# Graph network forward pass with edge, attention and MLP stages

A Trainium2 kernel in raw Bass, and a series of changes to it. Each change is traced through the code, then its result is given.

The kernel runs as a chain of stages; `stage_edges` walks 25 destination blocks of 125 nodes, and in each block a window of edge pairs, 250 edges at a time. Per pair the sync engine loads `ea`, ACT scales it into `f_hilo` and `f_low`, DVE forms the remainder and the one-hot tiles `dst_hot` and `src_hot`, and the tensor engine computes `mlp` in PSUM bank 7. ACT and DVE split the rectified `mlp` into `r_hi` and `r_lo`, while the tensor engine accumulates counts in banks 0 to 6; it then adds to `esum` in bank 6. At the end of a block ACT and DVE copy the sums to `a_out` and `e_out`, DVE derives `m_out`, and Pool stores them to DRAM. Semaphores order the engines, several with starting counts that the tensor engine adds so that the first pass does not wait for an earlier one.

## The inputs

The reference program's inputs, by name, type and shape:

~~~text
x: float32 [3125, 256]
src: int32 [50000]
dst: int32 [50000]
edge_attr_64: float32 [50000, 64]
L0_gnn_W1: float32 [256, 256]
L0_gnn_b1: float32 [256]
L0_gnn_W2: float32 [256, 256]
L0_gnn_b2: float32 [256]
L0_gnn_W3: float32 [256, 256]
L0_gnn_b3: float32 [256]
L1_gnn_Wv: float32 [256, 256]
L1_gnn_bv: float32 [256]
L1_gnn_wq: float32 [256]
L1_gnn_bq: float32 []
L1_gnn_wk: float32 [256]
L1_gnn_bk: float32 []
L2_gnn_eps: float32 []
L2_gnn_ee_w1: float32 [64, 256]
L2_gnn_ee_b1: float32 [256]
L2_gnn_ee_w2: float32 [256, 256]
L2_gnn_ee_b2: float32 [256]
L2_gnn_w1: float32 [256, 1024]
L2_gnn_b1: float32 [1024]
L2_gnn_g1: float32 [1024]
L2_gnn_be1: float32 [1024]
L2_gnn_w2: float32 [1024, 1024]
L2_gnn_b2: float32 [1024]
L2_gnn_g2: float32 [1024]
L2_gnn_be2: float32 [1024]
L2_gnn_w3: float32 [1024, 256]
L2_gnn_b3: float32 [256]
L2_gnn_bn_g: float32 [256]
L2_gnn_bn_b: float32 [256]
L3_gnn_W1: float32 [256, 256]
L3_gnn_a1_src: float32 [256]
L3_gnn_a1_dst: float32 [256]
L3_gnn_b1: float32 [256]
L3_gnn_W2: float32 [256, 256]
L3_gnn_a2_src: float32 [256]
L3_gnn_a2_dst: float32 [256]
L3_gnn_b2: float32 [256]
~~~

## The kernel

This version passes the check below. Parts that the changes do not touch are left out, as marked.

~~~python
import numpy as np
from contextlib import ExitStack
import concourse.bass as bass
from concourse import mybir
F32 = mybir.dt.float32
F16 = mybir.dt.float16
BF16 = mybir.dt.bfloat16
I32 = mybir.dt.int32
ALU = mybir.AluOpType
ACT = mybir.ActivationFunctionType
AX = mybir.AxisListType
N, D, E, EDIM, HID = 3125, 256, 50000, 64, 1024
P = 125
NB = N // P
NPAIR = E // (2 * P)
PAD = 128
LO = 2048.0
BIG = 1e30
LN_EPS = 1e-5
SLOPE = 0.2
GB = 5
NG = NB // GB
CENTER = 1562
TAKEN = []
class Core:
    pass
def sb_of(nc, ctx):
    return lambda name, shape, dt: ctx.enter_context(nc.sbuf_tensor(name, shape, dt))
def sem_of(nc, ctx):
    def sem(name):
        TAKEN.append(nc.alloc_semaphore(name))
        return TAKEN[-1]
    return sem
def recycle(nc):
    nc.clear_and_free_semaphores(TAKEN)
    TAKEN.clear()
    nc.all_engine_barrier()
def row_bcast(vec, parts, n):
    return bass.AP(vec.tensor, vec.offset, [[0, parts], [1, n]])
def stage_windows(nc, k, dst):
    with ExitStack() as ctx:
        sb, sem = sb_of(nc, ctx), sem_of(nc, ctx)
        H = NPAIR // 2
# ... lines 44 to 58 left out
        with nc.Block() as block:
            @block.sync
            def _(sp):
                sp.dma_start(pairs_i[:], dst.rearrange("(p a e) -> p a e", a=2, e=2 * P)).then_inc(s_in, 16)
                sp.wait_ge(s_win, 1)
                sp.dma_start(k.windows_dram, lohi_i[:]).then_inc(s_out, 16)
                sp.wait_ge(s_out, 16)
                sp.dma_start(k.windows[:], k.windows_dram.rearrange("b s -> (b s)")[None, :]).then_inc(s_out, 16)
                sp.wait_ge(s_out, 32)
            @block.gpsimd
            def _(pool):
                pool.memset(k.src_iota[:], 9999.0)
                pool.drain()
                pool.iota(k.src_iota[:, :, 0:P], pattern=[[P, NB], [1, P]], base=-CENTER, channel_multiplier=0,
                          allow_small_or_imprecise_dtypes=True)
                pool.iota(k.dst_iota[:], pattern=[[1, P]], base=0, channel_multiplier=0,
                          allow_small_or_imprecise_dtypes=True)
                pool.iota(blk_lo[:], pattern=[[0, 1]], base=0, channel_multiplier=P,
                          allow_small_or_imprecise_dtypes=True)
                pool.iota(blk_hi[:], pattern=[[0, 1]], base=P, channel_multiplier=P,
                          allow_small_or_imprecise_dtypes=True)
                pool.iota(pair_id[:], pattern=[[1, 2], [2, H]], base=1, channel_multiplier=0,
                          allow_small_or_imprecise_dtypes=True)
                pool.memset(k.ident[:], 0.0)
                pool.drain()
                pool.affine_select(out=k.ident[:], in_=k.ident[:], compare_op=ALU.not_equal, fill=1.0, base=0,
                                   pattern=[[-1, 128]], channel_multiplier=1)
                pool.drain().then_inc(s_tab, 1)
            @block.vector
            def _(dve):
                dve.memset(ones[:], 1.0)
                dve.wait_ge(s_in, 16)
                dve.tensor_copy(pairs[:], pairs_i[:])
                dve.drain()
                dve.tensor_reduce(ext[:, 0:2], pairs[:], AX.X, ALU.min)
                dve.tensor_reduce(ext[:, 2:4], pairs[:], AX.X, ALU.max)
                dve.wait_ge(s_tab, 1)
                dve.tensor_copy(k.ident16[:], k.ident[0:P, 0:P])
                dve.drain()
                for s in range(4):
                    dve.tensor_scalar(diag[:, s, :], k.ident[0:H, 0:H], ext[:, s:s + 1], None, ALU.mult)
                dve.drain().then_inc(s_diag, 1)
                dve.wait_ge(s_row, 1)
                dve.tensor_scalar(meets[:], rows[:, 2:4, :], blk_lo[:, 0:1], None, ALU.is_ge)
                dve.drain()
                dve.scalar_tensor_tensor(meets[:], rows[:, 0:2, :], blk_hi[:, 0:1], meets[:], ALU.is_lt, ALU.mult)
                dve.drain()
                dve.scalar_tensor_tensor(cand[:, 0], pair_id[:], float(NPAIR + 1), meets[:], ALU.subtract, ALU.mult)
                dve.tensor_tensor(cand[:, 1], pair_id[:], meets[:], ALU.mult)
                dve.drain()
                dve.tensor_reduce(lohi[:, 0:1], cand[:, 0], AX.XY, ALU.min)
                dve.tensor_reduce(lohi[:, 1:2], cand[:, 1], AX.XY, ALU.max)
                dve.drain()
                dve.tensor_scalar(lohi[:, 0:1], lohi[:, 0:1], float(NPAIR), float(NPAIR - 1), ALU.add, ALU.min)
                dve.drain()
                dve.scalar_tensor_tensor(lohi[:, 1:2], lohi[:, 0:1], 1.0, lohi[:, 1:2], ALU.add, ALU.max)
                dve.drain()
                dve.tensor_copy(lohi_i[:], lohi[:])
                dve.drain().then_inc(s_win, 1)
            @block.tensor
            def _(pe):
                pe.wait_ge(s_diag, 1)
                for s in range(4):
                    mm = pe.matmul(rows[:, s, :], ones[:, :], diag[:, s, :], start=(s == 0), stop=True,
                                   skip_group_check=True)
                mm.then_inc(s_row, 1)
def stage_edges(nc, k, srcT, dstT, eaT, ee_w1, ee_b1):
    SCALE = 16.0
    B_HI, B_LO = EDIM, 96
    with ExitStack() as ctx:
        sb, sem = sb_of(nc, ctx), sem_of(nc, ctx)
        ids_i = sb("ids_i", [P, 2, 2 * NPAIR], I32)
        src_f = sb("src_f", [P, 2 * NPAIR], F32)
        dst_f = sb("dst_f", [P, 2 * NPAIR], F32)
        dst_blk = sb("dst_blk", [P, P], F16)
        src_hot = sb("src_hot", [P, 2, NB, PAD], F16)
        dst_hot = sb("dst_hot", [P, 2, P], F16)
        sum_hot = sb("sum_hot", [P, 2, P], F16)
        ea = sb("ea", [128, 2, P], F32)
        f_hilo = sb("f_hilo", [128, 2, P], F16)
        f_low = sb("f_low", [B_LO + 1, 2, P], F16)
        w_in = sb("w_in_e", [128, 2, D], F32)
        w_hi = sb("w_hi_e", [128, D], F16)
        w_low = sb("w_low_e", [128, D], F16)
        r_hi = sb("r_hi", [P, 2, D + 1], F16)
        r_lo = sb("r_lo", [P, 2, D], F16)
        zero = sb("zero_e", [P, 512], F16)
        a_out = sb("a_out", [128, N], F16)
        m_out = sb("m_out", [128, N], BF16)
        e_out = sb("e_out", [P, D], F32)
        s_ids, s_w, s_set, s_store, s_mstore = (sem(x) for x in ("e_ids", "e_w", "e_set", "e_store", "e_mstore"))
        s_ea, s_fhi, s_flo, s_mlp, s_rhi, s_rlo, s_hot, s_acc, s_evac, s_free, s_masks, s_mfree = (sem(x) for x in (
            "e_ea", "e_fhi", "e_flo", "e_mlp", "e_rhi", "e_rlo", "e_hot", "e_acc", "e_evac", "e_free", "e_masks",
            "e_mfree"))
        s_used = [sem("e_used0"), sem("e_used1")]
        s_sumhot = sem("e_sumhot")
        s_seen = sem("e_seen")
        mlp = k.ps[0:P, 7, :].rearrange("p (i f) -> p i f", i=2)
        esum = k.ps[0:P, 6, 128:128 + D + 1]
        def chunk(c):
            return k.ps[:, c // 4, (c % 4) * P:(c % 4 + 1) * P]
        def window(eng, b):
            at2 = b * 2
            lo_at = k.windows[0:1, at2:at2 + 1] if isinstance(b, int) else k.windows[0:1, bass.ds(at2, 1)]
            hi_at = k.windows[0:1, at2 + 1:at2 + 2] if isinstance(b, int) else k.windows[0:1, bass.ds(at2 + 1, 1)]
            lo = eng.value_load(lo_at, min_val=0, max_val=NPAIR - 1)
            hi = eng.value_load(hi_at, min_val=1, max_val=NPAIR)
            return lo, hi
        def dram(t, b):
            return t[b] if isinstance(b, int) else t[bass.ds(b, 1)].rearrange("a p n -> (a p) n")
        with nc.Block() as block:
            @block.sync
            def _(sp):
                sp.dma_start(ids_i[:, 0], srcT).then_inc(s_ids, 16)
                sp.dma_start(ids_i[:, 1], dstT).then_inc(s_ids, 16)
                for half in range(2):
                    sp.dma_start(w_in[half * EDIM:(half + 1) * EDIM, 0, :], ee_w1).then_inc(s_w, 16)
                sp.wait_ge(s_set, 1)
                for row in (B_HI, B_LO):
                    sp.dma_start(w_in[row:row + 1, 1, :], ee_b1[None, :]).then_inc(s_w, 16)
                done = sp.alloc_register("sp_pairs")
                sp.reg_mov(done, 0)
                with sp.Fori(0, NB) as b:
                    lo, hi = window(sp, b)
                    with sp.Fori(lo, hi) as j:
                        t = sp.snap(done)
                        sp.wait_ge(s_flo, t + 1)
                        sp.wait_ge(s_fhi, t * 2 + 2)
                        for half in range(2):
                            sp.dma_start(ea[half * EDIM:(half + 1) * EDIM].rearrange("p i e -> p (i e)"),
                                         eaT[:, bass.ds(j * (2 * P), 2 * P)]).then_inc(s_ea, 16)
                        sp.reg_add(done, done, 1)
            @block.gpsimd
            def _(pool):
                with pool.Fori(0, NB) as b:
                    pool.wait_ge(s_evac, b * 2 + 4)
                    pool.sem_inc(s_seen, 1)
                    pool.dma_start(dram(k.a_dram, b), a_out[:]).then_inc(s_store, 16)
                    pool.dma_start(dram(k.e_dram, b), e_out[:]).then_inc(s_store, 16)
                    pool.wait_ge(s_store, b * 32 + 32)
                    pool.sem_inc(s_free, 1)
                    pool.wait_ge(s_masks, b + 1)
                    pool.sem_inc(s_seen, 1)
                    pool.dma_start(dram(k.m_dram, b), m_out[:]).then_inc(s_mstore, 16)
                    pool.wait_ge(s_mstore, b * 16 + 16)
                    pool.sem_inc(s_mfree, 1)
            @block.vector
            def _(dve):
                dve.memset(w_in[EDIM:128, 1, :], 0.0)
                dve.drain().then_inc(s_set, 1)
                dve.memset(zero[:], 0.0)
                dve.memset(r_hi[:, :, D:D + 1], 1.0)
                dve.memset(f_low[B_HI:B_LO], 1.0)
                dve.memset(f_low[B_LO:B_LO + 1], 1.0 / LO)
                dve.tensor_scalar(dst_blk[:], k.dst_iota[0:P], float(-CENTER), None, ALU.add)
                dve.wait_ge(s_ids, 32)
                dve.tensor_scalar(src_f[:], ids_i[:, 0], float(-CENTER), None, ALU.add)
                dve.tensor_scalar(dst_f[:], ids_i[:, 1], float(-CENTER), None, ALU.add)
                dve.wait_ge(s_w, 64)
                dve.tensor_copy(w_hi[:], w_in[:, 0, :])
                dve.tensor_scalar(w_in[EDIM:128, 1, :], w_in[EDIM:128, 1, :], SCALE, None, ALU.mult)
                dve.drain()
                dve.tensor_tensor(w_in[0:EDIM, 0, :], w_in[0:EDIM, 0, :], w_hi[0:EDIM], ALU.subtract)
                dve.tensor_copy(w_low[EDIM:128], w_in[EDIM:128, 1, :])
                dve.drain()
                dve.tensor_scalar(w_low[0:EDIM], w_in[0:EDIM, 0, :], LO, None, ALU.mult)
                dve.tensor_tensor(w_in[B_LO:B_LO + 1, 1, :], w_in[B_LO:B_LO + 1, 1, :], w_low[B_LO:B_LO + 1], ALU.subtract)
                dve.drain()
                dve.tensor_scalar(w_low[B_LO:B_LO + 1], w_in[B_LO:B_LO + 1, 1, :], LO, None, ALU.mult)
                dve.drain().then_inc(s_set, 1)
                done = dve.alloc_register("dve_pairs")
                dve.reg_mov(done, 0)
                def masks(b):
                    dve.wait_ge(s_evac, b * 2 + 4)
                    dve.wait_ge(s_mfree, b + 1)
                    dve.tensor_scalar(m_out[:], a_out[:], 0.0, -BIG, ALU.is_equal, ALU.mult)
                    dve.drain().then_inc(s_masks, 1)
                def body(b, first=False):
                    lo, hi = window(dve, b)
                    with dve.Fori(lo, hi) as j:
                        t = dve.snap(done)
                        dve.wait_ge(s_fhi, t * 2 + 4)
                        dve.scalar_tensor_tensor(f_hilo[EDIM:128], ea[EDIM:128], SCALE, f_hilo[EDIM:128], ALU.mult,
                                                 ALU.subtract).then_inc(s_flo, 1)
                        for i in range(2):
                            dve.wait_ge(s_used[i], t + 1)
                            dve.wait_ge(s_sumhot, t + 1)
                            dve.tensor_scalar(dst_hot[:, i, :], dst_blk[:], dst_f[:, bass.ds(j * 2 + i, 1)], None, ALU.is_equal)
                            dve.tensor_scalar(src_hot[:, i], k.src_iota[0:P], src_f[:, bass.ds(j * 2 + i, 1)], None,
                                              ALU.is_equal).then_inc(s_hot, 1)
                        dve.wait_ge(s_rhi, t + 1)
                        dve.scalar_tensor_tensor(r_lo[:], mlp[:], 0.0, r_hi[:, :, 0:D], ALU.max,
                                                 ALU.subtract).then_inc(s_rlo, 1)
                        dve.reg_add(done, done, 1)
                    dve.tensor_scalar(dst_blk[:], dst_blk[:], float(P), None, ALU.add)
                    if not first:
                        masks(b - 1)
                    dve.wait_ge(s_free, b + 1)
                    t = dve.snap(done)
                    dve.wait_ge(s_acc, t * 2 + 2)
                    dve.tensor_copy(a_out[:, 16 * P:24 * P].rearrange("p (k n) -> p k n", k=2), k.ps[:, 4:6, 0:4 * P])
                    dve.tensor_copy(a_out[:, 24 * P:], chunk(24))
                    dve.tensor_copy(col(k.deg, b), esum[:, D:D + 1])
                    dve.tensor_scalar(e_out[:], esum[:, 0:D], 1.0 / SCALE, None, ALU.mult)
                    dve.drain().then_inc(s_evac, 1)
                body(0, first=True)
                with dve.Fori(1, NB) as b:
                    body(b)
                masks(NB - 1)
            @block.scalar
            def _(act):
                act.preload_act_table(ACT.Relu)
                act.wait_ge(s_set, 2)
                done = act.alloc_register("act_pairs")
                act.reg_mov(done, 0)
                def body(b, first=False):
                    lo, hi = window(act, b)
                    with act.Fori(lo, hi) as j:
                        t = act.snap(done)
                        act.wait_ge(s_ea, t * 32 + 32)
                        act.wait_ge(s_mlp, t * 2 + 2)
                        act.activation(f_hilo[:], ea[:], ACT.Copy, scale=SCALE).then_inc(s_fhi, 1)
                        act.activation(f_low[0:EDIM], ea[0:EDIM], ACT.Copy, scale=SCALE / LO).then_inc(s_fhi, 1)
                        act.wait_ge(s_acc, t * 2 + 2)
                        act.wait_ge(s_mlp, t * 2 + 4)
                        act.activation(r_hi[:, :, 0:D], mlp[:], ACT.Relu).then_inc(s_rhi, 1)
                        act.wait_ge(s_hot, t * 2 + 2)
                        act.copy(sum_hot[:], dst_hot[:]).then_inc(s_sumhot, 1)
                        act.reg_add(done, done, 1)
                    if not first:
                        act.wait_ge(s_masks, b)
                    act.wait_ge(s_free, b + 1)
                    t = act.snap(done)
                    act.wait_ge(s_acc, t * 2 + 2)
                    act.copy(a_out[:, 0:16 * P].rearrange("p (k n) -> p k n", k=4), k.ps[:, 0:4, 0:4 * P])
                    act.drain().then_inc(s_evac, 1)
                body(0, first=True)
                with act.Fori(1, NB) as b:
                    body(b)
            @block.tensor
            def _(pe):
                pe.sem_inc(s_mlp, 2)
                pe.sem_inc(s_acc, 2)
                pe.sem_inc(s_evac, 2)
                pe.sem_inc(s_flo, 1)
                pe.sem_inc(s_sumhot, 1)
                pe.sem_inc(s_fhi, 2)
                pe.sem_inc(s_free, 1)
                pe.sem_inc(s_mfree, 1)
                pe.sem_inc(s_used[0], 1)
                pe.sem_inc(s_used[1], 1)
                pe.wait_ge(s_set, 2)
                done = pe.alloc_register("pe_pairs")
                pe.reg_mov(done, 0)
                with pe.Fori(0, NB) as b:
                    lo, hi = window(pe, b)
                    pe.wait_ge(s_evac, b * 2 + 2)
                    for bank in range(7):
                        pe.matmul(k.ps[:, bank, :], zero[:, 0:128], zero[:], start=True, stop=True,
                                  skip_group_check=True)
                    with pe.Fori(lo, hi) as j:
                        t = pe.snap(done)
                        pe.wait_ge(s_flo, t + 2)
                        for i in range(2):
                            pe.matmul(mlp[:, i], f_hilo[:, i, :], w_hi[:], start=True, stop=False,
                                      skip_group_check=True)
                            pe.matmul(mlp[:, i], f_low[:, i, :], w_low[0:B_LO + 1], start=False, stop=True,
                                      skip_group_check=True).then_inc(s_mlp, 1)
                        for i in range(2):
                            pe.wait_ge(s_hot, t * 2 + (i + 1))
                            for c in range(NB):
                                mm = pe.matmul(chunk(c), src_hot[:, i, c, :], dst_hot[:, i, :], start=False, stop=False,
                                               skip_group_check=True)
                            mm.then_inc(s_used[i], 1)
                        pe.wait_ge(s_rlo, t + 1)
                        pe.wait_ge(s_sumhot, t + 2)
                        for i in range(2):
                            pe.matmul(esum, sum_hot[:, i, :], r_hi[:, i, :], start=False, stop=False,
                                      skip_group_check=True)
                            pe.matmul(esum[:, 0:D], sum_hot[:, i, :], r_lo[:, i, :], start=False, stop=False,
                                      skip_group_check=True).then_inc(s_acc, 1)
                        pe.reg_add(done, done, 1)
def in_steps(eng, step, tail):
    for i in range(GB):
        step(i, i)
    with eng.Fori(1, NG) as it:
        for i in range(GB):
            step(it * GB + i, i)
    for i in range(tail):
        step(NB + i, i)
def at(s, lag, first=0):
    return not isinstance(s, int) or first <= s - lag < NB
def slot(s, lag, i):
    return (i - lag) % GB
BANK3 = (0, 1, 0, 1, 2)
def split(dve, hi, lo, x2048):
    dve.tensor_scalar(hi, x2048, 1.0 / LO, None, ALU.mult)
    dve.drain()
    return dve.scalar_tensor_tensor(lo, hi, -LO, x2048, ALU.mult, ALU.add)
def stage_first_split(nc, k, x, parts):
    with ExitStack() as ctx:
# ... lines 360 to 362 left out
        with nc.Block() as block:
            @block.sync
            def _(sp):
                sp.dma_start(k.xs[:], x.rearrange("(b p) d -> p b d", p=P)).then_inc(s_x, 16)
            @block.scalar
            def _(act):
                act.wait_ge(s_deg, 1)
                act.activation(k.dinv[:], k.deg1[:], ACT.Sqrt).then_inc(s_root, 1)
            @block.vector
            def _(dve):
                dve.tensor_scalar(k.deg1[:], k.deg[:], 1.0, None, ALU.add).then_inc(s_deg, 1)
                dve.wait_ge(s_root, 1)
                dve.reciprocal(k.dinv[:], k.dinv[:])
                dve.drain()
                dve.tensor_scalar(k.dinv_lo[:], k.dinv[:], LO, None, ALU.mult)
                dve.wait_ge(s_x, 16)
                dve.drain()
                with dve.Fori(0, NB) as b:
                    dve.tensor_scalar(g[:, 0, :], k.xs[:, bass.ds(b, 1), :].rearrange("p a d -> p (a d)"),
                                      k.dinv_lo[:, bass.ds(b, 1)], None, ALU.mult)
                    dve.drain()
                    out = parts[:, bass.ds(b, 1), :].rearrange("p a d -> p (a d)")
                    split(dve, out[:, 0:D], out[:, D:2 * D], g[:, 0, :])
                    dve.drain()
def blk(t, b):
    if isinstance(b, int):
        return t[:, b, :]
    return t[:, bass.ds(b, 1), :].rearrange("p a n -> p (a n)")
def col(t, b):
    return t[:, b:b + 1] if isinstance(b, int) else t[:, bass.ds(b, 1)]
def stage_aggregate(nc, k, name, parts, finish, w, bias, out_parts=None, rb1=None, eps=None):
    gin = finish == "gin"
    with ExitStack() as ctx:
        sb0, sem0 = sb_of(nc, ctx), sem_of(nc, ctx)
        sb = lambda n, s, d: sb0(f"{name}_{n}", s, d)
        sem = lambda n: sem0(f"{name}_{n}")
        a_ring = sb("a_ring", [128, GB, N], F16)
        wt = sb("w", [128, 2, D], F32)
        brow = sb("bias", [P, D], F32)
# ... lines 402 to 420 left out
        with nc.Block() as block:
            @block.sync
            def _(sp):
                sp.dma_start(wt[:], w.rearrange("(h p) n -> p h n", h=2)).then_inc(s_w, 16)
                sp.dma_start(brow[:], row_bcast(bias, P, D)).then_inc(s_w, 16)
                if gin:
                    sp.dma_start(rb1row[:], row_bcast(rb1, P, D)).then_inc(s_w, 16)
                    sp.dma_start(eps1[:], row_bcast(eps, P, 1)).then_inc(s_w, 16)
                for i in range(GB):
                    sp.dma_start(a_ring[:, i, :], k.a_dram[i]).then_inc(s_a[i], 16)
                    if gin:
                        sp.dma_start(e_in[:, i, :], k.e_dram[i]).then_inc(s_e[i], 16)
                with sp.Fori(1, NG) as it:
                    for i in range(GB):
                        b = it * GB + i
                        sp.wait_ge(s_agg, it * GB + (i - GB + 1))
                        sp.dma_start(a_ring[:, i, :], k.a_dram[bass.ds(b, 1)].rearrange("a p n -> (a p) n")).then_inc(s_a[i], 16)
                        if gin:
                            sp.wait_ge(s_er, it * GB + (i - GB + 1))
                            sp.dma_start(e_in[:, i, :], k.e_dram[bass.ds(b, 1)].rearrange("a p n -> (a p) n")).then_inc(s_e[i], 16)
            @block.tensor
            def _(pe):
                pe.wait_ge(s_w, 16 * nw)
                def step(s, i, it=None):
                    if at(s, 0):
                        pe.wait_ge(s_a[i], 16 if it is None else it * 16 + 16)
                        bank = BANK3[i]
                        for c in range(NB):
                            pe.matmul(k.ps[0:P, bank, :], a_ring[0:P, i, c * P:(c + 1) * P], parts[:, c, :],
                                      start=(c == 0), stop=False)
                        pe.matmul(k.ps[0:P, bank, :], k.ident16[:], blk(parts, s), start=False,
                                  stop=True).then_inc(s_agg, 1)
                    if at(s, 1):
# ... lines 454 to 477 left out
            def _(act):
                def step(s, i):
                    if at(s, 0):
                        act.wait_ge(s_agg, s + 1)
                        act.mul(z_lo[:, i, :], k.ps[0:P, BANK3[i], D:2 * D], 1.0 / LO).then_inc(s_zlo, 1)
                    if at(s, 1):
                        act.wait_ge(s_tr, s)
                        if not isinstance(s, int) or s >= GB + 1:
                            act.wait_ge(s_y, s - GB)
                        act.copy(zt[:, slot(s, 1, i)], ps_t).then_inc(s_zt, 1)
                in_steps(act, step, 1)
            @block.vector
            def _(dve):
                dve.wait_ge(s_w, 16 * nw)
                if gin:
                    dve.tensor_scalar(rb1row[:], rb1row[:], 0.0, None, ALU.max)
                    dve.tensor_scalar(eps1[:], eps1[:], 1.0, None, ALU.add)
                    dve.drain()
                def step(s, i, it=None):
# ... lines 497 to 503 left out
                    if at(s, 2):
                        b = s - 2
                        dve.wait_ge(s_y, s - 1)
                        if gin:
# ... lines 508 to 513 left out
                            dve.drain()
                            return
                        dve.scalar_tensor_tensor(t[:], ps_y, col(k.dinv, b), brow[:], ALU.mult,
                                                 ALU.add).then_inc(s_post, 1)
                        dve.drain()
                        if finish == "gcn":
                            dve.tensor_scalar(g[:], t[:], 0.0, col(k.dinv_lo, b), ALU.max, ALU.mult)
                            dve.drain()
                            out = blk(out_parts, b)
# ... lines 523 to 535 left out
def stage_project(nc, k, name, source, norm, w=None, bias=None, wq=None, wk=None, bq=None, bk=None, parts=None):
    project = w is not None
    with ExitStack() as ctx:
# ... lines 539 to 556 left out
        with nc.Block() as block:
            @block.sync
            def _(sp):
                if project:
                    sp.dma_start(wt[:], w.rearrange("(h p) n -> p h n", h=2)).then_inc(s_w, 16)
                    sp.dma_start(wqk[:, 0, :], row_bcast(wq, P, D)).then_inc(s_w, 16)
                    sp.dma_start(wqk[:, 1, :], row_bcast(wk, P, D)).then_inc(s_w, 16)
                    if bias is not None:
                        sp.dma_start(brow[:], row_bcast(bias, P, D)).then_inc(s_w, 16)
                    if bq is not None:
                        sp.dma_start(bqk[:, 0:1], row_bcast(bq, P, 1)).then_inc(s_w, 16)
                        sp.dma_start(bqk[:, 1:2], row_bcast(bk, P, 1)).then_inc(s_w, 16)
            @block.scalar
            def _(act):
                if norm:
                    act.wait_ge(s_var, 1)
                    act.activation(k.rstd[:], k.rstd[:], ACT.Sqrt).then_inc(s_root, 1)
                if not project:
                    return
                def step(s, i):
                    act.wait_ge(s_tr, s + 1)
                    act.copy(xt[:, i], ps_t[BANK3[i]]).then_inc(s_xt, 1)
                in_steps(act, step, 0)
            @block.tensor
            def _(pe):
                if not project:
                    return
                pe.wait_ge(s_w, 16 * loads)
                def step(s, i):
                    if at(s, 0):
                        pe.wait_ge(s_x, s + 1)
                        for h in range(2):
                            tr = pe.transpose(ps_t[BANK3[i]][:, h, :], xin[:, i, h * 128:(h + 1) * 128],
                                              k.ident[0:P, 0:P])
                        tr.then_inc(s_tr, 1)
                    if at(s, 1):
                        j = slot(s, 1, i)
                        pe.wait_ge(s_xt, s)
                        if not isinstance(s, int) or s >= 3:
                            pe.wait_ge(s_h, s - 2)
                        for h in range(2):
                            mm = pe.matmul(ps_y[BANK3[j]], xt[:, j, h, :], wt[:, h, :], start=(h == 0), stop=(h == 1))
                        mm.then_inc(s_y, 1)
                in_steps(pe, step, 1)
            @block.vector
            def _(dve):
# ... lines 603 to 614 left out
                def step(s, i):
                    if at(s, 0):
                        if norm:
                            dve.tensor_scalar(blk(k.xs, s), blk(k.xs, s), col(k.mean, s), col(k.rstd, s),
                                              ALU.subtract, ALU.mult)
                            dve.drain()
                        if project:
# ... lines 622 to 624 left out
                        if parts is not None:
                            dve.tensor_scalar(g[:], blk(k.xs, s), LO, None, ALU.mult)
                            dve.drain()
                            out = blk(parts, s)
# ... lines 629 to 653 left out
def stage_attention(nc, k, name, finish, bias=None):
    GW = GB * P
    AHEAD = 20
    E_SLOTS, P_SLOTS = 2, 3
    with ExitStack() as ctx:
        sb0, sem0 = sb_of(nc, ctx), sem_of(nc, ctx)
        sb = lambda n, s, d: sb0(f"{name}_{n}", s, d)
        sem = lambda n: sem0(f"{name}_{n}")
        counts = sb("counts", [128, NG, GB, GB * P], F16)
        masks = sb("masks", [128, NG, GB, GB * P], BF16)
        brow = sb("bias", [P, D], F32)
# ... lines 665 to 679 left out
        s_w, s_max, s_qmax, s_tr, s_diag, s_bc, s_r, s_e, s_x, s_p, s_pv, s_out, s_set = (sem(v) for v in (
            "w", "max", "qmax", "tr", "diag", "bc", "r", "e", "x", "p", "pv", "out", "set"))
        def spread(r):
            return (k.ps[0:P, 5 + 2 * r, 0:4 * P].rearrange("p (j n) -> p j n", j=4),
                    k.ps[0:P, 6, r * P:(r + 1) * P])
        def piece(dram, g, n):
            src = dram[g * GB:(g + 1) * GB] if isinstance(g, int) else dram[bass.ds(g * GB, GB)]
            return src.rearrange("b p n -> p b n")[:, :, n * GB * P:(n + 1) * GB * P]
        def chunk(tile, c):
            return tile[0:P, c // GB, :, (c % GB) * P:(c % GB + 1) * P]
        def e_slot(c):
            return c % E_SLOTS if c < NB - 1 else E_SLOTS
        def p_slot(c):
            return c % P_SLOTS if c < NB - 1 else P_SLOTS
        def maxima(c):
            return range(NB * c // AHEAD, NB * (c + 1) // AHEAD) if c < AHEAD else ()
        def groups(eng, body):
            body(0, True, False)
            with eng.Fori(1, NG - 1) as g:
                body(g, False, False)
            body(NG - 1, False, True)
        with nc.Block() as block:
            @block.sync
            def _(sp):
                if bias is not None:
                    sp.dma_start(brow[:], row_bcast(bias, P, D)).then_inc(s_w, 16)
                for n in range(NG):
                    sp.dma_start(masks[:, n], piece(k.m_dram, 0, n)).then_inc(s_mask[n], 16)
                for n in range(NG):
                    sp.dma_start(counts[:, n], piece(k.a_dram, 0, n)).then_inc(s_cnt[n], 16)
                for n in range(NG):
                    sp.wait_ge(s_max, GB * (n + 1))
                    sp.dma_start(masks[:, n], piece(k.m_dram, 1, n)).then_inc(s_mask[n], 16)
                def body(g, last_mask):
                    for n in range(NG):
                        if not last_mask:
                            sp.wait_ge(s_max, g * NB + (NB + GB * (n + 1)))
                            sp.dma_start(masks[:, n], piece(k.m_dram, g + 2, n)).then_inc(s_mask[n], 16)
                        sp.wait_ge(s_p, g * NB + GB * (n + 1))
                        sp.dma_start(counts[:, n], piece(k.a_dram, g + 1, n)).then_inc(s_cnt[n], 16)
                with sp.Fori(0, NG - 2) as g:
                    body(g, False)
                body(NG - 2, True)
            @block.scalar
            def _(act):
                act.preload_act_table(ACT.Exp)
                def body(g, first, last):
                    act.wait_ge(s_bc, g + 1)
                    if not first:
                        act.wait_ge(s_e, g * NB)
                    for r in range(2):
                        many, one = spread(r)
                        act.copy(rrow[:, r, 0:4, :], many)
                        act.copy(rrow[:, r, 4, :], one)
                    act.drain().then_inc(s_r, 1)
                    for c in range(NB):
                        if not (first and c < E_SLOTS):
                            act.wait_ge(s_x, g * NB + (c - E_SLOTS + 1))
                        m = e_slot(c)
                        act.activation(e[:, m, 0, :], rrow[:, 0].rearrange("p j n -> p (j n)"), ACT.Exp,
                                       bias=k.q[:, c:c + 1])
                        act.activation(e[:, m, 1, :], rrow[:, 1].rearrange("p j n -> p (j n)"), ACT.Exp,
                                       bias=k.q_slope[:, c:c + 1]).then_inc(s_e, 1)
                groups(act, body)
            @block.vector
            def _(dve):
# ... lines 746 to 750 left out
                def greatest(g, c):
# ... lines 752 to 755 left out
                    else:
                        dve.wait_ge(s_max, g * NB + c)
                        dve.scalar_tensor_tensor(qmax[:], chunk(masks, c), k.q[:, c:c + 1], qmax[:], ALU.add,
                                                 ALU.max).then_inc(s_max, 1)
                def of_group(tile, g):
                    return tile[:, g * GB:(g + 1) * GB] if isinstance(g, int) else tile[:, bass.ds(g * GB, GB)]
                def limits(g):
# ... lines 763 to 804 left out
                def body(g, first, last):
                    for c in range(NB):
# ... lines 807 to 810 left out
                        dve.tensor_tensor(x[:].rearrange("p j n -> p (j n)"), e[:, m, 0, :], e[:, m, 1, :],
                                          ALU.max).then_inc(s_x, 1)
                        if not last:
                            for n in maxima(c):
# ... lines 815 to 872 left out
def stage_mlp(nc, k, w):
    KH = HID // 128
    with ExitStack() as ctx:
# ... lines 876 to 905 left out
        with nc.Block() as block:
            @block.sync
            def _(sp):
                sp.dma_start(w1[:], w["w1"].rearrange("(c p) n -> p c n", p=128)).then_inc(s_w, 16)
                sp.dma_start(w2[:], w["w2"].rearrange("(c p) n -> p c n", p=128)).then_inc(s_w, 16)
                sp.dma_start(w3[:], w["w3"].rearrange("(c p) n -> p c n", p=128)).then_inc(s_w, 16)
                for n, v in enumerate(("b1", "b2")):
                    sp.dma_start(rows[:, n, :], row_bcast(w[v], P, HID)).then_inc(s_w, 16)
                for n, v in enumerate(("b3", "bn_g", "bn_b")):
                    sp.dma_start(rows3[:, n, :], row_bcast(w[v], P, D)).then_inc(s_w, 16)
                for n, v in enumerate(("g1", "be1", "g2", "be2")):
                    with nc.allow_non_contiguous_dma(reason="4 vectors of 1024"):
                        sp.dma_start(cols[:, n, :], w[v].rearrange("(c p) -> p c", p=128)).then_inc(s_w, 16)
# ... lines 919 to 925 left out
            def _(pe):
                pe.wait_ge(s_w, 16 * 12)
                def turn_input(b):
                    pe.wait_ge(s_in, b + 1)
                    for h in range(2):
                        tr = pe.transpose(ps_h[:, h, :], hin[:, h * 128:(h + 1) * 128], k.ident[0:P, 0:P])
                    tr.then_inc(s_tr0, 1)
                def first(b, begin=False):
                    pe.wait_ge(s_ht, b + 1)
                    if not begin:
# ... lines 936 to 941 left out
                def turn(l, b):
                    pe.wait_ge(s_un[l], b + 1)
                    for c in range(KH):
                        tr = pe.transpose(ps_u[:, c // 4, c % 4, :], un[:, l, c * 128:(c + 1) * 128], k.ident[0:P, 0:P])
                        if c % 4 == 3:
                            tr.then_inc(s_tr[l], 1)
                def second(b, n, bring_in=False):
                    for c in range(KH):
                        if n == 0:
# ... lines 951 to 956 left out
                def third(b):
                    for c in range(KH):
                        pe.wait_ge(s_ut[1], b * KH + (c + 1))
                        mm = pe.matmul(ps_3, ut[:, 1, c, :], w3[:, c, :], start=(c == 0), stop=(c == KH - 1))
                    mm.then_inc(s_mm[2], 1)
                def before():
                    turn_input(0)
                    first(0, begin=True)
# ... lines 965 to 985 left out
            def _(act):
                act.preload_act_table(ACT.Sqrt)
                act.wait_ge(s_w, 16 * 12)
                def head(b):
                    act.wait_ge(s_tr0, b + 1)
                    act.copy(ht[:], ps_h).then_inc(s_ht, 1)
                def root(l, b):
                    act.wait_ge(s_var[l], b + 1)
                    act.activation(rs[:, l, 0:1], rs[:, l, 0:1], ACT.Sqrt).then_inc(s_root[l], 1)
                def hidden(l, b):
                    root(l, b)
                    act.wait_ge(s_scale[l], b + 1)
                    act.activation(un[:, l, :], u[:, l, :], ACT.Identity, bias=rs[:, l, 1:2],
                                   scale=rs[:, l, 0:1]).then_inc(s_un[l], 1)
                def turned(l, b):
                    for c in range(KH):
                        if c % 4 == 0:
                            act.wait_ge(s_tr[l], b * 2 + (c // 4 + 1))
                        act.activation(ut[:, l, c, :], ps_u[:, c // 4, c % 4, :], ACT.Relu,
                                       bias=cols[:, 2 * l + 1, c:c + 1],
                                       scale=cols[:, 2 * l, c:c + 1]).then_inc(s_ut[l], 1)
                def before():
                    head(0)
                    hidden(0, 0)
# ... lines 1010 to 1029 left out
            def _(dve):
                dve.wait_ge(s_w, 16 * 12)
                def scales(l, b):
# ... lines 1033 to 1037 left out
                    dve.drain()
                def hidden(l, b, begin=False):
                    dve.wait_ge(s_mm[l], b * (l + 1) + (l + 1))
                    if not begin:
# ... lines 1042 to 1049 left out
                    dve.scalar_tensor_tensor(rs[:, l, 1:2], mv[:, l, 0:1], -1.0, rs[:, l, 0:1], ALU.mult,
                                             ALU.mult).then_inc(s_scale[l], 1)
                def bring(b, begin=False):
                    if not begin:
                        dve.wait_ge(s_tr0, b)
                    dve.tensor_scalar(hin[:], blk(k.y, b), 1.0, None, ALU.mult).then_inc(s_in, 1)
# ... lines 1056 to 1074 left out
                def before():
                    bring(0, begin=True)
                    hidden(0, 0, begin=True)
# ... lines 1078 to 1094 left out
            def _(sp):
                for b in range(NB):
                    sp.dma_start(diag[:, b, :], k.a_dram[b, 0:P, b * P:(b + 1) * P]).then_inc(s_in, 16)
                    sp.dma_start(open_[:, b, :], k.m_dram[b, 0:P, b * P:(b + 1) * P]).then_inc(s_in, 16)
                sp.wait_ge(s_add, 1)
                for b in range(NB):
                    sp.dma_start(k.a_dram[b, 0:P, b * P:(b + 1) * P], diag[:, b, :]).then_inc(s_out, 16)
                    sp.dma_start(k.m_dram[b, 0:P, b * P:(b + 1) * P], open_[:, b, :]).then_inc(s_out, 16)
                sp.wait_ge(s_out, 32 * NB)
            @block.vector
            def _(dve):
                dve.wait_ge(s_in, 32 * NB)
                each = k.ident16[:].unsqueeze(1).to_broadcast([P, NB, P])
                dve.tensor_tensor(diag[:], diag[:], each, ALU.add)
                dve.scalar_tensor_tensor(open_[:], each, 0.0, open_[:], ALU.is_equal, ALU.mult)
                dve.drain().then_inc(s_add, 1)
# ... lines 1111 to 1116 left out
            def _(sp):
                sp.dma_start(out.rearrange("(b p) d -> p b d", p=P), k.xs[:]).then_inc(s_store, 16)
                sp.wait_ge(s_store, 16)
def program(nc, ins, outs, upto=99):
    TAKEN.clear()
    with ExitStack() as ctx:
        sb = sb_of(nc, ctx)
        k = Core()
        k.ps = ctx.enter_context(nc.psum_tensor("ps", [128, 8, 512], F32))
# ... lines 1126 to 1132 left out
        k.windows_dram = nc.dram_tensor("windows_dram", (NB, 2), I32).ap()
        k.a_dram = nc.dram_tensor("a_dram", (NB, 128, N), F16).ap()
        k.m_dram = nc.dram_tensor("m_dram", (NB, 128, N), BF16).ap()
        k.e_dram = nc.dram_tensor("e_dram", (NB, P, D), F32).ap()
# ... lines 1137 to 1143 left out
        def finish():
            stage_last(nc, k, outs["out"])
# ... lines 1146 to 1179 left out
_AS_THEY_ARE = ("x", "dst", "L0_gnn_b1", "L0_gnn_b2", "L0_gnn_b3", "L1_gnn_Wv", "L1_gnn_bv", "L1_gnn_wq", "L1_gnn_bq",
# ... lines 1181 to 1184 left out
def kernel(**inputs):
# ... lines 1186 to 1194 left out
    ins = {n: nc.dram_tensor("in_" + n, v.shape, mybir.dt.from_np(v.dtype), kind="ExternalInput").ap()
           for n, v in a.items()}
    out = nc.dram_tensor("out_x", (N, D), F32, kind="ExternalOutput").ap()
# ... lines 1198 to 1201 left out
~~~

## The check

Each version is built for the chip and then run in the instruction-level simulator with its race detector on. The run must end, and the outputs must be finite and agree with the reference within bounds. A version can fail by a data race (a PSUM bank conflict among them), a semaphore race, a deadlock, NaN or inf, wrong values, a read of memory that it has not written, or a refusal by the build. The simulator fills memory that was never written with NaN and refuses most reads of bytes that still belong to an earlier tile.

## Change 1, to the kernel above

~~~diff
--- before.py
+++ after.py
@@ -133,7 +133,6 @@
         dst_blk = sb("dst_blk", [P, P], F16)
         src_hot = sb("src_hot", [P, 2, NB, PAD], F16)
         dst_hot = sb("dst_hot", [P, 2, P], F16)
-        sum_hot = sb("sum_hot", [P, 2, P], F16)
         ea = sb("ea", [128, 2, P], F32)
         f_hilo = sb("f_hilo", [128, 2, P], F16)
         f_low = sb("f_low", [B_LO + 1, 2, P], F16)
@@ -151,8 +150,6 @@
             "e_ea", "e_fhi", "e_flo", "e_mlp", "e_rhi", "e_rlo", "e_hot", "e_acc", "e_evac", "e_free", "e_masks",
             "e_mfree"))
         s_used = [sem("e_used0"), sem("e_used1")]
-        s_sumhot = sem("e_sumhot")
-        s_seen = sem("e_seen")
         mlp = k.ps[0:P, 7, :].rearrange("p (i f) -> p i f", i=2)
         esum = k.ps[0:P, 6, 128:128 + D + 1]
         def chunk(c):
@@ -192,13 +189,11 @@
             def _(pool):
                 with pool.Fori(0, NB) as b:
                     pool.wait_ge(s_evac, b * 2 + 4)
-                    pool.sem_inc(s_seen, 1)
                     pool.dma_start(dram(k.a_dram, b), a_out[:]).then_inc(s_store, 16)
                     pool.dma_start(dram(k.e_dram, b), e_out[:]).then_inc(s_store, 16)
                     pool.wait_ge(s_store, b * 32 + 32)
                     pool.sem_inc(s_free, 1)
                     pool.wait_ge(s_masks, b + 1)
-                    pool.sem_inc(s_seen, 1)
                     pool.dma_start(dram(k.m_dram, b), m_out[:]).then_inc(s_mstore, 16)
                     pool.wait_ge(s_mstore, b * 16 + 16)
                     pool.sem_inc(s_mfree, 1)
@@ -241,14 +236,15 @@
                         dve.scalar_tensor_tensor(f_hilo[EDIM:128], ea[EDIM:128], SCALE, f_hilo[EDIM:128], ALU.mult,
                                                  ALU.subtract).then_inc(s_flo, 1)
                         for i in range(2):
+                            dve.wait_ge(s_acc, t * 2 + (i + 1))
+                            dve.tensor_scalar(dst_hot[:, i, :], dst_blk[:], dst_f[:, bass.ds(j * 2 + i, 1)], None, ALU.is_equal)
                             dve.wait_ge(s_used[i], t + 1)
-                            dve.wait_ge(s_sumhot, t + 1)
-                            dve.tensor_scalar(dst_hot[:, i, :], dst_blk[:], dst_f[:, bass.ds(j * 2 + i, 1)], None, ALU.is_equal)
                             dve.tensor_scalar(src_hot[:, i], k.src_iota[0:P], src_f[:, bass.ds(j * 2 + i, 1)], None,
                                               ALU.is_equal).then_inc(s_hot, 1)
-                        dve.wait_ge(s_rhi, t + 1)
-                        dve.scalar_tensor_tensor(r_lo[:], mlp[:], 0.0, r_hi[:, :, 0:D], ALU.max,
-                                                 ALU.subtract).then_inc(s_rlo, 1)
+                        for i in range(2):
+                            dve.wait_ge(s_rhi, t * 2 + (i + 1))
+                            dve.scalar_tensor_tensor(r_lo[:, i, :], mlp[:, i], 0.0, r_hi[:, i, 0:D], ALU.max,
+                                                     ALU.subtract).then_inc(s_rlo, 1)
                         dve.reg_add(done, done, 1)
                     dve.tensor_scalar(dst_blk[:], dst_blk[:], float(P), None, ALU.add)
                     if not first:
@@ -280,10 +276,9 @@
                         act.activation(f_hilo[:], ea[:], ACT.Copy, scale=SCALE).then_inc(s_fhi, 1)
                         act.activation(f_low[0:EDIM], ea[0:EDIM], ACT.Copy, scale=SCALE / LO).then_inc(s_fhi, 1)
                         act.wait_ge(s_acc, t * 2 + 2)
-                        act.wait_ge(s_mlp, t * 2 + 4)
-                        act.activation(r_hi[:, :, 0:D], mlp[:], ACT.Relu).then_inc(s_rhi, 1)
-                        act.wait_ge(s_hot, t * 2 + 2)
-                        act.copy(sum_hot[:], dst_hot[:]).then_inc(s_sumhot, 1)
+                        for i in range(2):
+                            act.wait_ge(s_mlp, t * 2 + (i + 3))
+                            act.activation(r_hi[:, i, 0:D], mlp[:, i], ACT.Relu).then_inc(s_rhi, 1)
                         act.reg_add(done, done, 1)
                     if not first:
                         act.wait_ge(s_masks, b)
@@ -301,7 +296,6 @@
                 pe.sem_inc(s_acc, 2)
                 pe.sem_inc(s_evac, 2)
                 pe.sem_inc(s_flo, 1)
-                pe.sem_inc(s_sumhot, 1)
                 pe.sem_inc(s_fhi, 2)
                 pe.sem_inc(s_free, 1)
                 pe.sem_inc(s_mfree, 1)
@@ -330,12 +324,11 @@
                                 mm = pe.matmul(chunk(c), src_hot[:, i, c, :], dst_hot[:, i, :], start=False, stop=False,
                                                skip_group_check=True)
                             mm.then_inc(s_used[i], 1)
-                        pe.wait_ge(s_rlo, t + 1)
-                        pe.wait_ge(s_sumhot, t + 2)
                         for i in range(2):
-                            pe.matmul(esum, sum_hot[:, i, :], r_hi[:, i, :], start=False, stop=False,
+                            pe.wait_ge(s_rlo, t * 2 + (i + 1))
+                            pe.matmul(esum, dst_hot[:, i, :], r_hi[:, i, :], start=False, stop=False,
                                       skip_group_check=True)
-                            pe.matmul(esum[:, 0:D], sum_hot[:, i, :], r_lo[:, i, :], start=False, stop=False,
+                            pe.matmul(esum[:, 0:D], dst_hot[:, i, :], r_lo[:, i, :], start=False, stop=False,
                                       skip_group_check=True).then_inc(s_acc, 1)
                         pe.reg_add(done, done, 1)
 def in_steps(eng, step, tail):
~~~

The change removes `sum_hot`, has the `esum` matmuls read `dst_hot`, whose rewrite now waits on `s_acc`, produces `r_hi` and `r_lo` one half at a time, and drops the `s_seen` increments. Two things are to be checked: whether the PE, ACT and DVE accesses to the two `mlp` halves in one PSUM bank stay apart, and whether the Pool stores stay ordered behind the `s_evac` and `s_masks` waits.

`mlp` is `k.ps[0:P, 7, :]`: bank 7 on partitions 0 to 124, half 0 in the first 256 fp32 columns, half 1 in the rest. `s_mlp` starts at 2; in pair `t` the tensor engine raises it to `2t + 3` after half 0's matmuls and to `2t + 4` after half 1's. `act.wait_ge(s_mlp, t * 2 + (i + 3))` lets ACT read `mlp[:, 0]` at `2t + 3`, and no line orders that read against half 1's matmuls. The Trainium skill ("PSUM — Partial Sum Buffer") forbids two engines in one bank and quadrant at once, disjoint columns included, so the read collides. DVE reading half 0 beside ACT reading half 1 is a second clash; it needs ACT's first `s_rhi` increment, so it comes later.

`s_evac` starts at 2 and gains one ACT and one DVE drain per block, so `b * 2 + 4` covers both. `s_masks` gains one DVE drain per block, matching `b + 1`. Nothing waits on `s_seen`. The Pool stores stay ordered; bank 7 does not.

Verdict: it fails with a data race.

Result: the version failed with a data race.

~~~text
PsumBankConflict: PSUM bank conflict (core 0): Activation READ(ps) and the earlier PE WRITE(ps) both use PSUM bank 7, partitions 0-31, and nothing orders them: the earlier instruction is PE instruction #15 and engine Activation is only synchronized with PE instructions through #13. Two engines may not access one 2048-byte PSUM bank within the same 32-partition quadrant at the same time, reads included and whether or not their bytes overlap (here partitions 0-124 on PE and 0-124 on Activation): the bank is one single-ported RAM per partition and the hardware does not arbitrate. On trn2 the NEFF runs to completion and NRT reports TRAINIUM_NC_ERROR_TYPE_PSUM_COLLISION (NRT_EXEC_COMPLETED_WITH_ERR, code 1004), a colliding read can return corrupted data and a colliding Activation or DVE write is mostly dropped; measured for every pairing of a PE write, an Activation read or write and a DVE read or write in one block, clean across quadrants and across banks. Order the two with a semaphore wait, or put them on different banks. (neuron-cc's scheduler fences such pairs, in a pass concourse does not run; Tile serializes the accesses to each PSUM bank.)
[cut]
~~~

## Change 2, to the kernel above

~~~diff
--- before.py
+++ after.py
@@ -134,7 +134,7 @@
         src_hot = sb("src_hot", [P, 2, NB, PAD], F16)
         dst_hot = sb("dst_hot", [P, 2, P], F16)
         sum_hot = sb("sum_hot", [P, 2, P], F16)
-        ea = sb("ea", [128, 2, P], F32)
+        ea = sb("ea", [128, 2, 2 * P], F32)
         f_hilo = sb("f_hilo", [128, 2, P], F16)
         f_low = sb("f_low", [B_LO + 1, 2, P], F16)
         w_in = sb("w_in_e", [128, 2, D], F32)
@@ -152,7 +152,7 @@
             "e_mfree"))
         s_used = [sem("e_used0"), sem("e_used1")]
         s_sumhot = sem("e_sumhot")
-        s_seen = sem("e_seen")
+        s_seen, s_ready = sem("e_seen"), sem("e_ready")
         mlp = k.ps[0:P, 7, :].rearrange("p (i f) -> p i f", i=2)
         esum = k.ps[0:P, 6, 128:128 + D + 1]
         def chunk(c):
@@ -164,6 +164,8 @@
             lo = eng.value_load(lo_at, min_val=0, max_val=NPAIR - 1)
             hi = eng.value_load(hi_at, min_val=1, max_val=NPAIR)
             return lo, hi
+        def slot_of(tile, t):
+            return tile[:, bass.ds(t % 2, 1)].rearrange("p a (i e) -> p (a i) e", i=2)
         def dram(t, b):
             return t[b] if isinstance(b, int) else t[bass.ds(b, 1)].rearrange("a p n -> (a p) n")
         with nc.Block() as block:
@@ -184,8 +186,9 @@
                         t = sp.snap(done)
                         sp.wait_ge(s_flo, t + 1)
                         sp.wait_ge(s_fhi, t * 2 + 2)
+                        sp.wait_ge(s_ea, t * 32 + 32)
                         for half in range(2):
-                            sp.dma_start(ea[half * EDIM:(half + 1) * EDIM].rearrange("p i e -> p (i e)"),
+                            sp.dma_start(ea[half * EDIM:(half + 1) * EDIM, bass.ds(t % 2, 1)].rearrange("p a e -> p (a e)"),
                                          eaT[:, bass.ds(j * (2 * P), 2 * P)]).then_inc(s_ea, 16)
                         sp.reg_add(done, done, 1)
             @block.gpsimd
@@ -237,8 +240,8 @@
                     lo, hi = window(dve, b)
                     with dve.Fori(lo, hi) as j:
                         t = dve.snap(done)
-                        dve.wait_ge(s_fhi, t * 2 + 4)
-                        dve.scalar_tensor_tensor(f_hilo[EDIM:128], ea[EDIM:128], SCALE, f_hilo[EDIM:128], ALU.mult,
+                        dve.wait_ge(s_fhi, t * 2 + 6)
+                        dve.scalar_tensor_tensor(f_hilo[EDIM:128], slot_of(ea[EDIM:128], t), SCALE, f_hilo[EDIM:128], ALU.mult,
                                                  ALU.subtract).then_inc(s_flo, 1)
                         for i in range(2):
                             dve.wait_ge(s_used[i], t + 1)
@@ -275,10 +278,11 @@
                     lo, hi = window(act, b)
                     with act.Fori(lo, hi) as j:
                         t = act.snap(done)
-                        act.wait_ge(s_ea, t * 32 + 32)
                         act.wait_ge(s_mlp, t * 2 + 2)
-                        act.activation(f_hilo[:], ea[:], ACT.Copy, scale=SCALE).then_inc(s_fhi, 1)
-                        act.activation(f_low[0:EDIM], ea[0:EDIM], ACT.Copy, scale=SCALE / LO).then_inc(s_fhi, 1)
+                        act.wait_ge(s_ea, t * 32 + 64)
+                        act.sem_inc(s_ready, 1)
+                        act.activation(f_hilo[:], slot_of(ea, t), ACT.Copy, scale=SCALE).then_inc(s_fhi, 1)
+                        act.activation(f_low[0:EDIM], slot_of(ea[0:EDIM], t), ACT.Copy, scale=SCALE / LO).then_inc(s_fhi, 1)
                         act.wait_ge(s_acc, t * 2 + 2)
                         act.wait_ge(s_mlp, t * 2 + 4)
                         act.activation(r_hi[:, :, 0:D], mlp[:], ACT.Relu).then_inc(s_rhi, 1)
@@ -300,9 +304,10 @@
                 pe.sem_inc(s_mlp, 2)
                 pe.sem_inc(s_acc, 2)
                 pe.sem_inc(s_evac, 2)
-                pe.sem_inc(s_flo, 1)
+                pe.sem_inc(s_flo, 2)
+                pe.sem_inc(s_ea, 32)
                 pe.sem_inc(s_sumhot, 1)
-                pe.sem_inc(s_fhi, 2)
+                pe.sem_inc(s_fhi, 4)
                 pe.sem_inc(s_free, 1)
                 pe.sem_inc(s_mfree, 1)
                 pe.sem_inc(s_used[0], 1)
@@ -331,11 +336,10 @@
                                                skip_group_check=True)
                             mm.then_inc(s_used[i], 1)
                         pe.wait_ge(s_rlo, t + 1)
-                        pe.wait_ge(s_sumhot, t + 2)
                         for i in range(2):
-                            pe.matmul(esum, sum_hot[:, i, :], r_hi[:, i, :], start=False, stop=False,
+                            pe.matmul(esum, dst_hot[:, i, :], r_hi[:, i, :], start=False, stop=False,
                                       skip_group_check=True)
-                            pe.matmul(esum[:, 0:D], sum_hot[:, i, :], r_lo[:, i, :], start=False, stop=False,
+                            pe.matmul(esum[:, 0:D], dst_hot[:, i, :], r_lo[:, i, :], start=False, stop=False,
                                       skip_group_check=True).then_inc(s_acc, 1)
                         pe.reg_add(done, done, 1)
 def in_steps(eng, step, tail):
~~~

The change gives `ea` two slots with raised starting counts, and makes the `esum` matmuls read `dst_hot` without waiting on `s_sumhot`. Two things are to be checked: whether the tensor engine's `s_flo` wait of `t + 2` still implies that pair `t`'s `f_hilo` is complete, and whether `dst_hot` is rewritten only after the previous pair's `esum` matmuls have read it.

`pe.sem_inc(s_flo, 2)` now starts `s_flo` at 2, and DVE adds one per pair with its write of `f_hilo[EDIM:128]`. The count is therefore `t + 2` after pair `t - 1` and `t + 3` after pair `t`. The tensor engine keeps `pe.wait_ge(s_flo, t + 2)`. For pair 0 that asks for 2, which the starting count meets alone. Its other waits before the first `mlp` matmul, on `s_set` and on `s_evac` at 2, report only setup. Nothing orders that matmul's read of `f_hilo` behind ACT's `act.activation(f_hilo[:], slot_of(ea, t), ACT.Copy, scale=SCALE).then_inc(s_fhi, 1)`, so the two race.

The `esum` matmuls now read `dst_hot`. DVE rewrites it once `s_used[i]` and `s_sumhot` reach `t + 1`. The first is raised by the chunk matmuls, issued before `esum`; the second by ACT's copy. Neither reports the `esum` reads, so this is a second race. It needs pair 1's rewrite, while the `f_hilo` race is at pair 0's first matmul and is met first.

Verdict: it fails with a data race.

Result: the version failed with a data race.

~~~text
RaceCondition: Single-core race (core 0)
READ(f_hilo) without proper synchronization with prior op WRITE(f_hilo) which is Activation instruction #1, but this READ is only synchronized with Activation instructions through #0.
Prior Instruction I-546 : ACT Activation out=[dt.float16@f_hilo_set:[[250, 128], [1, 250]]] in=[dt.float32@ea_set:R[Activation_tmp_544][[500, 128], [1, 250]], 0, 16, 0] func=ActivationFunctionType.Copy  update:S[e_fhi]++1
Current Instruction I-726 :  PE Matmult wait:S[e_flo]>=R[PE_tmp_723] out=[dt.float32@ps_set+3584:[[4096, 125], [1, 256]]] in=[dt.float16@w_hi_e_set:[[256, 128], [1, 256]], dt.float16@f_hilo_set:[[250, 128], [1, 125]]] start_tensor_calc=True stop_tensor_calc=False tile_size=(128, 128) tile_position=(0, 0) 
~~~

## Change 3, to the kernel above

~~~diff
--- before.py
+++ after.py
@@ -133,7 +133,6 @@
         dst_blk = sb("dst_blk", [P, P], F16)
         src_hot = sb("src_hot", [P, 2, NB, PAD], F16)
         dst_hot = sb("dst_hot", [P, 2, P], F16)
-        sum_hot = sb("sum_hot", [P, 2, P], F16)
         ea = sb("ea", [128, 2, P], F32)
         f_hilo = sb("f_hilo", [128, 2, P], F16)
         f_low = sb("f_low", [B_LO + 1, 2, P], F16)
@@ -152,7 +151,7 @@
             "e_mfree"))
         s_used = [sem("e_used0"), sem("e_used1")]
         s_sumhot = sem("e_sumhot")
-        s_seen = sem("e_seen")
+        s_seen, s_ready = sem("e_seen"), sem("e_ready")
         mlp = k.ps[0:P, 7, :].rearrange("p (i f) -> p i f", i=2)
         esum = k.ps[0:P, 6, 128:128 + D + 1]
         def chunk(c):
@@ -192,13 +191,13 @@
             def _(pool):
                 with pool.Fori(0, NB) as b:
                     pool.wait_ge(s_evac, b * 2 + 4)
-                    pool.sem_inc(s_seen, 1)
+                    pool.drain()
                     pool.dma_start(dram(k.a_dram, b), a_out[:]).then_inc(s_store, 16)
                     pool.dma_start(dram(k.e_dram, b), e_out[:]).then_inc(s_store, 16)
                     pool.wait_ge(s_store, b * 32 + 32)
                     pool.sem_inc(s_free, 1)
                     pool.wait_ge(s_masks, b + 1)
-                    pool.sem_inc(s_seen, 1)
+                    pool.drain()
                     pool.dma_start(dram(k.m_dram, b), m_out[:]).then_inc(s_mstore, 16)
                     pool.wait_ge(s_mstore, b * 16 + 16)
                     pool.sem_inc(s_mfree, 1)
@@ -241,9 +240,9 @@
                         dve.scalar_tensor_tensor(f_hilo[EDIM:128], ea[EDIM:128], SCALE, f_hilo[EDIM:128], ALU.mult,
                                                  ALU.subtract).then_inc(s_flo, 1)
                         for i in range(2):
+                            dve.wait_ge(s_acc, t * 2 + (i + 1))
+                            dve.tensor_scalar(dst_hot[:, i, :], dst_blk[:], dst_f[:, bass.ds(j * 2 + i, 1)], None, ALU.is_equal)
                             dve.wait_ge(s_used[i], t + 1)
-                            dve.wait_ge(s_sumhot, t + 1)
-                            dve.tensor_scalar(dst_hot[:, i, :], dst_blk[:], dst_f[:, bass.ds(j * 2 + i, 1)], None, ALU.is_equal)
                             dve.tensor_scalar(src_hot[:, i], k.src_iota[0:P], src_f[:, bass.ds(j * 2 + i, 1)], None,
                                               ALU.is_equal).then_inc(s_hot, 1)
                         dve.wait_ge(s_rhi, t + 1)
@@ -282,8 +281,6 @@
                         act.wait_ge(s_acc, t * 2 + 2)
                         act.wait_ge(s_mlp, t * 2 + 4)
                         act.activation(r_hi[:, :, 0:D], mlp[:], ACT.Relu).then_inc(s_rhi, 1)
-                        act.wait_ge(s_hot, t * 2 + 2)
-                        act.copy(sum_hot[:], dst_hot[:]).then_inc(s_sumhot, 1)
                         act.reg_add(done, done, 1)
                     if not first:
                         act.wait_ge(s_masks, b)
@@ -301,7 +298,6 @@
                 pe.sem_inc(s_acc, 2)
                 pe.sem_inc(s_evac, 2)
                 pe.sem_inc(s_flo, 1)
-                pe.sem_inc(s_sumhot, 1)
                 pe.sem_inc(s_fhi, 2)
                 pe.sem_inc(s_free, 1)
                 pe.sem_inc(s_mfree, 1)
@@ -331,11 +327,10 @@
                                                skip_group_check=True)
                             mm.then_inc(s_used[i], 1)
                         pe.wait_ge(s_rlo, t + 1)
-                        pe.wait_ge(s_sumhot, t + 2)
                         for i in range(2):
-                            pe.matmul(esum, sum_hot[:, i, :], r_hi[:, i, :], start=False, stop=False,
+                            pe.matmul(esum, dst_hot[:, i, :], r_hi[:, i, :], start=False, stop=False,
                                       skip_group_check=True)
-                            pe.matmul(esum[:, 0:D], sum_hot[:, i, :], r_lo[:, i, :], start=False, stop=False,
+                            pe.matmul(esum[:, 0:D], dst_hot[:, i, :], r_lo[:, i, :], start=False, stop=False,
                                       skip_group_check=True).then_inc(s_acc, 1)
                         pe.reg_add(done, done, 1)
 def in_steps(eng, step, tail):
~~~

The change removes `sum_hot` and `s_sumhot` traffic, lets the `esum` matmuls read `dst_hot`, guards its rewrite with `s_acc`, and replaces the Pool `s_seen` increments with drains. Two things are to be checked: whether `s_acc` at `t * 2 + (i + 1)` covers every earlier read of `dst_hot[:, i, :]`, and whether the Pool stores stay ordered behind the `s_evac` and `s_masks` waits.

Half `i` of `dst_hot` is read by 25 chunk matmuls and then by two `esum` matmuls, the last of which increments `s_acc`. `s_acc` starts at 2, so half `i` of pair `t - 1` brings it to 2 + 2(t - 1) + i + 1 = 2t + i + 1, exactly what `dve.wait_ge(s_acc, t * 2 + (i + 1))` asks. The Trainium skill ("TensorE: Matmul & The Clock Gate") states that matmuls complete in program order, so the chunk reads are over too. ACT no longer reads the tile. Pair 0 asks for 1 and 2, and the start is 2. Pair `t - 1`'s `esum` needs `s_rlo` at `t`, which DVE has already given, so no circle forms.

`s_evac` starts at 2; ACT and DVE each add one per block, on a drain behind their writes. `pool.wait_ge(s_evac, b * 2 + 4)` needs both. `s_masks` gains one per block behind `m_out`, and `b + 1` needs it. No line waits on `s_seen`, so swapping its increments for drains leaves both waits ahead of the stores.

Verdict: it passes the check.

Result: the version passed the check.
